# Adjacency transpose reworked to move int8 pairs as two-byte elements, with rows interleaved across tile pairs

A Trainium2 kernel in raw Bass, reviewed for correctness before it was run.

## The reference

~~~python
import numpy as np
import jax
import jax.numpy as jnp
def _softmax(x, axis=-1):
    return jax.nn.softmax(x, axis=axis)
def _gelu(x):
    return jax.nn.gelu(x, approximate=True)
def _silu(x):
    return jax.nn.silu(x)
def _sigmoid(x):
    return jax.nn.sigmoid(x)
def _layernorm(x, axis=-1, eps=1e-5):
    m = jnp.mean(x, axis=axis, keepdims=True)
    v = jnp.var(x, axis=axis, keepdims=True)
    return (x - m) / jnp.sqrt(v + eps)
def _scatter_add(tgt, idx, src, axis=0):
    return tgt.at[idx].add(src)
def _segment_sum(src, seg, n):
    return jax.ops.segment_sum(src, seg, n)
kernel_name = 'mk_adj_resnorm_d1_adj_512_8852c8'
def setup_inputs(seed: int = 0):
    np.random.seed(seed)
    _w = jnp.asarray
    def _rec_inputs():
        import jax
        import jax.numpy as jnp
        _gk = jax.random.key(seed)
        x = -0.000929 + 1 * jax.random.normal(jax.random.fold_in(_gk, 1), (8, 2048, 512), jnp.float32)
        _a = jax.random.bernoulli(jax.random.fold_in(_gk, 2), 0.0078125, (2048, 2048))
        adj = _a.astype(jnp.int32)
        return x, adj
    x, adj = _rec_inputs()
    def _L0_gnn_setup():
        import jax, jax.numpy as jnp
        import numpy as np
        B, K, DIN, DOUT = (32, 64, 512, 512)
        key = jax.random.key(seed)
        k1, k2, k3, k4 = jax.random.split(key, 4)
        x = jax.random.normal(k1, (B, K, DIN), dtype=jnp.float32)
        adj = jax.random.randint(k2, (K, K), 0, 2, dtype=jnp.int32)
        W = jax.random.normal(k3, (DOUT, 2 * DIN), dtype=jnp.float32) * 0.02
        b = jax.random.normal(k4, (DOUT,), dtype=jnp.float32) * 0.02
        return {'x': x, 'adj': adj, 'W': W, 'b': b}
    _L0_gnn_all = _L0_gnn_setup()
    _L0_gnn_in = {k: v for k, v in _L0_gnn_all.items() if k in ('W', 'b', )}
    del _L0_gnn_all
    return {
        "x": x,
        "adj": adj,
        "L0_gnn_W": _L0_gnn_in["W"],
        "L0_gnn_b": _L0_gnn_in["b"],
    }
def reference(x, adj, L0_gnn_W, L0_gnn_b):
    import jax
    import jax.numpy as jnp
    def _L0_gnn_ref(x, adj, W, b):
        import jax, jax.numpy as jnp
        import numpy as np
        B, K, DIN, DOUT = (32, 64, 512, 512)
        Din = x.shape[-1]
        Wi, Wj = (W[:, :Din], W[:, Din:])
        mi = jnp.einsum('bkd,od->bko', x, Wi)
        mj = jnp.einsum('bkd,od->bko', x, Wj)
        a = adj.astype(x.dtype)
        deg = a.sum(axis=1)
        out = deg[None, :, None] * (mi + b) + jnp.einsum('ij,bjo->bio', a, mj)
        return out
    x = _layernorm(x + _L0_gnn_ref(x, adj, L0_gnn_W, L0_gnn_b), axis=-1)
    return x
_drawn_inputs = setup_inputs
def setup_inputs(seed=0):
    import zlib
    import numpy as np
    out = dict(_drawn_inputs(seed))
    spreads = {}
    factors = {}
    for name, (base, spread) in spreads.items():
        noise = np.random.default_rng([zlib.crc32(name.encode()), seed]).standard_normal(out[name].shape)
        drawn = base * np.exp(spread * noise) if base else spread * noise
        out[name] = jnp.asarray(drawn.astype(out[name].dtype))
    for name, factor in factors.items():
        out[name] = (out[name] * factor).astype(out[name].dtype)
    return out
~~~

## The kernel before

This version passed the check below.

~~~python
import concourse.bass as bass
from concourse import mybir
from contextlib import ExitStack
def bass_adj_resnorm(nc, x, adj, W, b, out):
    fp32 = mybir.dt.float32
    fp32r = mybir.dt.float32r
    bf16 = mybir.dt.bfloat16
    i32 = mybir.dt.int32
    u32 = mybir.dt.uint32
    i8 = mybir.dt.int8
    ALU = mybir.AluOpType
    ACT = mybir.ActivationFunctionType
    NB, N, D = x.shape
    DO = W.shape[0]
    P = 128
    NT = N // P
    DK = D // P
    OT = DO // P
    B = 32
    Q = P // B
    GT = 4
    NG = NT // GT
    NP = NT // 2
    HALF = NT // 2
    WARM_UP = 48
    LN = 7
    EPS = 1e-5
    HI_BITS = 0xFFFFF000
    x_pairs = x.rearrange("b (q s p) d -> (b q) p s d", s=2, p=P)
    out_pairs = out.rearrange("b (q s p) d -> (b q) p s d", s=2, p=P)
    adj_tiles = adj.rearrange("(t p) n -> t p n", p=P)
    w_rows = W.rearrange("(t p) d -> p t d", p=P)
    ctx = ExitStack()
    with ctx:
        def sb(name, shape, dt):
            return ctx.enter_context(nc.sbuf_tensor(name, shape, dt))
        def pb(name):
            return ctx.enter_context(nc.psum_tensor(name, [P, 512], fp32))
        def sem(name):
            return ctx.enter_context(nc.semaphore(name))
        adjT8 = sb("adjT8", [P, NT, NT, P], i8)
        adjT = [sb(f"adjT{s}", [P, NT, P], fp32r) for s in range(2)]
        mj_hi = sb("mj_hi", [P, NT, DO], fp32r)
        mj_lo = sb("mj_lo", [P, NT, DO], fp32r)
        r = sb("r", [P, NT, DO], fp32)
        WT = sb("WT", [P, 2 * DK, DO], fp32)
        x_in = [sb(f"x_in{s}", [P, 2, D], fp32) for s in range(2)]
        xT = [sb(f"xT{s}", [P, 2, DK, P], fp32) for s in range(2)]
        mj_top = [sb(f"mj_top{s}", [P, DO], fp32) for s in range(2)]
        stage = sb("stage", [P, OT, 2 * D], fp32)
        adj_in = [stage[:, 2 * s:2 * s + 2, :].rearrange("p t d -> p (t d)").bitcast(i32) for s in range(2)]
        adj_bf = [sb(f"adj_bf{s}", [P, N], bf16) for s in range(2)]
        bias = sb("bias", [P, DO], fp32)
        deg = sb("deg", [P, NT], fp32)
        ident = sb("ident", [P, P], fp32)
        ident_bf = sb("ident_bf", [P, P], bf16)
        stats = sb("stats", [P, 6], fp32)
        mean_var = sb("mean_var", [P, 2], fp32)
        var_eps = sb("var_eps", [P, 1], fp32)
        std = sb("std", [P, 1], fp32)
        inv0 = sb("inv0", [P, 1], fp32)
        newton = sb("newton", [P, 2], fp32)
        inv_std = sb("inv_std", [P, 1], fp32)
        aux_ps = [pb(f"aux_ps{s}") for s in range(2)]
        mj_ps = [pb(f"mj_ps{s}") for s in range(2)]
        mi_ps = [pb(f"mi_ps{s}") for s in range(2)]
        agg_ps = [pb(f"agg_ps{s}") for s in range(2)]
        wT_ps = [agg_ps[0], agg_ps[1], aux_ps[0], aux_ps[1]]
        adjT_ps = [a[:, :].bitcast(bf16) for a in aux_ps]
        x_loaded = [sem(f"x_loaded{s}") for s in range(2)]
        w_loaded = [sem("wi_loaded"), sem("wj_loaded0"), sem("wj_loaded1")]
        b_loaded = sem("b_loaded")
        x0_loaded = sem("x0_loaded")
        xT0_ready = sem("xT0_ready")
        adj_loaded = [sem(f"adj_loaded{s}") for s in range(2)]
        out_stored = sem("out_stored")
        zeroed = sem("zeroed")
        ident_ready = sem("ident_ready")
        wT_in_psum = sem("wT_in_psum")
        wT_ready = sem("wT_ready")
        xT_ready = sem("xT_ready")
        mj_ready = sem("mj_ready")
        mi_ready = sem("mi_ready")
        top_ready = sem("top_ready")
        hi_ready = sem("hi_ready")
        lo_ready = sem("lo_ready")
        r_ready = sem("r_ready")
        adj_cast = sem("adj_cast")
        adjT_in_psum = sem("adjT_in_psum")
        adjT8_ready = sem("adjT8_ready")
        adjT_ready = sem("adjT_ready")
        agg_ready = sem("agg_ready")
        degb_ready = sem("degb_ready")
        sum_ready = sem("sum_ready")
        ln_step = sem("ln_step")
        std_ready = sem("std_ready")
        norm_ready = sem("norm_ready")
        block = ctx.enter_context(nc.Block())
        def over_batches(eng, batch):
            batch(0)
            with eng.Fori(1, NB - 1) as bt:
                batch(bt)
            batch(NB - 1)
        def over_groups(eng, bt, group, last_apart=True):
            first = 0
            if isinstance(bt, int) and bt == 0:
                group(0)
                first = 1
            end = NG - 1 if last_apart else NG
            with eng.Fori(first, end) as g:
                group(g)
            if last_apart:
                group(NG - 1)
        def known(*v):
            return all(isinstance(a, int) for a in v)
        @block.sync
        def _(sp):
            def load_pair(q, slot):
                sp.dma_start(x_in[slot][:, :, :], x_pairs[q]).then_inc(x_loaded[slot], 16)
            def load_next(q, slot):
                sp.wait_ge(r_ready, 2 * (q - 1))
                load_pair(q, slot)
            def load_adj(t, slot):
                sp.wait_ge(adj_cast, t - 1)
                sp.dma_start(adj_in[slot], adj_tiles[t]).then_inc(adj_loaded[slot], 16)
            sp.dma_start(x_in[0][:, 0, :], x_pairs[0][:, 0, :]).then_inc(x0_loaded, 16)
            for h in range(2):
                cols = slice(D + h * D // 2, D + (h + 1) * D // 2)
                sp.dma_start(stage[:, :, cols], w_rows[:, :, cols]).then_inc(w_loaded[1 + h], 16)
            sp.dma_start(x_in[0][:, 1, :], x_pairs[0][:, 1, :]).then_inc(x_loaded[0], 16)
            load_pair(1, 1)
            sp.dma_start(stage[:, :, :D], w_rows[:, :, :D]).then_inc(w_loaded[0], 16)
            sp.dma_start(bias[:, :], b.partition_broadcast(P)).then_inc(b_loaded, 16)
            sp.wait_ge(wT_in_psum, 2 * DK)
            for slot in range(2):
                sp.dma_start(adj_in[slot], adj_tiles[slot]).then_inc(adj_loaded[slot], 16)
            def batch(bt):
                if known(bt) and bt == 0:
                    load_adj(2, 0)
                    load_adj(3, 1)
                    with sp.Fori(1, NG) as g:
                        for s in range(2):
                            load_next(2 * g + s, s)
                            for u in range(2):
                                load_adj(4 * g + 2 * s + u, u)
                else:
                    with sp.Fori(1, NG) as g:
                        for s in range(2):
                            load_next(NP * bt + 2 * g + s, s)
                if not (known(bt) and bt == NB - 1):
                    for s in range(2):
                        load_next(NP * bt + NP + s, s)
                final = known(bt) and bt == NB - 1
                with sp.Fori(0, NP - 1 if final else NP) as k:
                    sp.wait_ge(norm_ready, NT * bt + 2 * k + 2)
                    sp.dma_start(out_pairs[NP * bt + k], r[:, bass.ds(2 * k, 2), :]).then_inc(out_stored, 16)
                if final:
                    for i in range(NT - 2, NT):
                        sp.wait_ge(norm_ready, NT * bt + i + 1)
                        sp.dma_start(out_pairs[NP * NB - 1][:, i % 2, :], r[:, i, :]).then_inc(out_stored, 16)
            over_batches(sp, batch)
            sp.wait_ge(out_stored, 16 * (NP * NB + 1))
        @block.gpsimd
        def _(pool):
            for m in (ident, ident_bf):
                pool.memset(m[:, :], 0.0).then_inc(zeroed, 1)
            pool.wait_ge(zeroed, 2)
            for m in (ident, ident_bf):
                pool.affine_select(out=m[:, :], in_=m[:, :], compare_op=ALU.not_equal, fill=1.0, base=0,
                                   pattern=[[-1, P]], channel_multiplier=1).then_inc(ident_ready, 1)
        @block.tensor
        def _(pe):
            def transpose_w(half):
                for k in range(DK):
                    if k % (DK // 2) == 0 and (half or not k):
                        pe.wait_ge(w_loaded[half + 2 * k // DK], 16)
                    if half == 0:
                        pe.wait_ge(wT_ready, k + 1)
                    for t in range(OT):
                        last = nc.tensor.transpose(wT_ps[k][:, t * P:(t + 1) * P],
                                                   stage[:, t, half * D + k * P:half * D + (k + 1) * P],
                                                   ident[:, :])
                    last.then_inc(wT_in_psum, 1)
            def transpose_adj(t):
                pe.wait_ge(adj_cast, t + 1)
                for h in range(2):
                    if not (known(t) and t == 0):
                        pe.wait_ge(adjT8_ready, 2 * t - 1 + h)
                    for c in range(HALF):
                        j = h * HALF + c
                        last = nc.tensor.transpose(adjT_ps[h][:, c * P:(c + 1) * P],
                                                   adj_bf[t_slot[0]][:, j * P:(j + 1) * P], ident_bf[:, :])
                    last.then_inc(adjT_in_psum, 1)
            t_slot = [0]
            def project(n, u, dst, half, free, ready, wait_free):
                if wait_free:
                    pe.wait_ge(free, n - 1)
                for k in range(DK):
                    last = nc.tensor.matmul(dst[u % 2][:, :], xT[u // 2][:, u % 2, k, :], WT[:, half * DK + k, :],
                                            start=(k == 0), stop=(k == DK - 1))
                last.then_inc(ready, 1)
            def aggregate(bt, i, s, first, wait_free):
                m = NT * bt + i
                if wait_free:
                    pe.wait_ge(sum_ready, m - 1)
                pe.wait_ge(adjT_ready, m + 1)
                if first:
                    pe.wait_ge(hi_ready, NT * bt + NT - 2)
                for j in range(NT):
                    if first and j >= NT - 2:
                        n = NT * bt + j
                        pe.wait_ge(hi_ready, n + 1)
                        pe.wait_ge(lo_ready, n + 1)
                    for part in (mj_hi, mj_lo):
                        last = nc.tensor.matmul(agg_ps[s][:, :], adjT[s][:, j, :], part[:, j, :],
                                                start=(j == 0 and part is mj_hi),
                                                stop=(j == NT - 1 and part is mj_lo))
                last.then_inc(agg_ready, 1)
            def batch(bt):
                zero = known(bt) and bt == 0
                def group(g):
                    start = zero and known(g) and g == 0
                    for u in range(GT):
                        n = NT * bt + GT * g + u
                        if start and u == 0:
                            pe.wait_ge(xT0_ready, 1)
                        elif start and u == 1:
                            pe.wait_ge(xT_ready, 1)
                        elif u % 2 == 0:
                            pe.wait_ge(xT_ready, NP * bt + 2 * g + u // 2 + 1)
                        if start and u == 0:
                            pe.wait_ge(wT_ready, DK)
                        project(n, u, mj_ps, 1, lo_ready, mj_ready, not (start and u < 2))
                        if start and u == 0:
                            transpose_w(0)
                            pe.wait_ge(wT_ready, 2 * DK)
                        project(n, u, mi_ps, 0, r_ready, mi_ready, not (start and u < 2))
                        if zero and not (start and u == 0):
                            t_slot[0] = (u - 1) % 2
                            transpose_adj(GT * g + u - 1)
                over_groups(pe, bt, group, last_apart=False)
                if zero:
                    t_slot[0] = (NT - 1) % 2
                    transpose_adj(NT - 1)
                for i in range(2):
                    aggregate(bt, i, i, i == 0, not (zero))
                with pe.Fori(1, NP) as k:
                    for i in range(2):
                        aggregate(bt, 2 * k + i, i, False, True)
            pe.wait_ge(ident_ready, 2)
            with pe.Fori(0, WARM_UP // 4) as _:
                for _ in range(4):
                    nc.tensor.matmul(mi_ps[0][:, 0:P], ident_bf[:, :], ident_bf[:, :], start=True, stop=True)
            transpose_w(1)
            over_batches(pe, batch)
        @block.scalar
        def _(act):
            def copy_wT(half, k):
                act.wait_ge(wT_in_psum, (1 - half) * DK + k + 1)
                nc.scalar.activation(WT[:, half * DK + k, :], wT_ps[k][:, :], ACT.Copy).then_inc(wT_ready, 1)
            def cast_adj(t, s, wait_free):
                if wait_free:
                    act.wait_ge(adjT_in_psum, 2 * t - 2)
                act.wait_ge(adj_loaded[s], 8 * (t - s) + 16)
                nc.scalar.activation(adj_bf[s][:, :], adj_in[s], ACT.Copy,
                                     accum_out=deg[:, bass.ds(t, 1)]).then_inc(adj_cast, 1)
            def copy_adjT(t):
                for h in range(2):
                    act.wait_ge(adjT_in_psum, 2 * t + h + 1)
                    nc.scalar.activation(
                        adjT8[:, bass.ds(t, 1), h * HALF:(h + 1) * HALF, :].rearrange("p a t i -> p (a t i)"),
                        adjT_ps[h], ACT.Copy).then_inc(adjT8_ready, 1)
            def copy_hi(n, t, s):
                act.wait_ge(top_ready, n + 1)
                nc.scalar.activation(mj_hi[:, bass.ds(t, 1), :].rearrange("p t d -> p (t d)"),
                                     mj_top[s][:, :], ACT.Copy).then_inc(hi_ready, 1)
            def widen_adjT(i, s):
                nc.scalar.activation(adjT[s][:, :, :].rearrange("p t i -> p (t i)"),
                                     adjT8[:, bass.ds(i, 1), :, :].rearrange("p a t i -> p (a t i)"),
                                     ACT.Copy).then_inc(adjT_ready, 1)
            def root(m):
                act.wait_ge(ln_step, LN * m + 3)
                nc.scalar.activation(std[:, :], var_eps[:, :], ACT.Sqrt).then_inc(std_ready, 1)
            def batch(bt):
                zero = known(bt) and bt == 0
                def group(g):
                    start = zero and known(g) and g == 0
                    end = known(g) and g == NG - 1
                    if end:
                        for i in range(2):
                            widen_adjT(i, i)
                    for u in range(GT):
                        n = NT * bt + GT * g + u
                        if zero:
                            cast_adj(GT * g + u, u % 2, not (start and u < 2))
                            if not (start and u == 0):
                                copy_adjT(GT * g + u - 1)
                        copy_hi(n, GT * g + u, u % 2)
                over_groups(act, bt, group)
                if zero:
                    copy_adjT(NT - 1)
                with act.Fori(0, NP - 1) as k:
                    for i in range(2):
                        m = NT * bt + 2 * k + i
                        act.wait_ge(agg_ready, m + 1)
                        widen_adjT(2 * k + i + 2, i)
                        root(m)
                for i in range(2):
                    root(NT * bt + NT - 2 + i)
            for half in (1, 0):
                for k in range(DK):
                    copy_wT(half, k)
            over_batches(act, batch)
        @block.vector
        def _(dve):
            def slot(buf, t):
                return buf[:, bass.ds(t, 1), :].rearrange("p t d -> p (t d)")
            def split_mj(n, t, s, wait_free):
                if wait_free:
                    dve.wait_ge(hi_ready, n - 1)
                dve.wait_ge(mj_ready, n + 1)
                nc.vector.tensor_scalar(mj_top[s][:, :].bitcast(u32), mj_ps[s][:, :].bitcast(u32),
                                        HI_BITS, None, ALU.bitwise_and).then_inc(top_ready, 1)
                dve.wait_ge(top_ready, n + 1)
                nc.vector.tensor_tensor(slot(mj_lo, t), mj_ps[s][:, :], mj_top[s][:, :],
                                        ALU.subtract).then_inc(lo_ready, 1)
            def transpose_pair(q, slot, quadrants, slot_value):
                if quadrants[0] == 0:
                    dve.wait_ge(x_loaded[slot], slot_value)
                for a in quadrants:
                    blocks = x_in[slot][a * B:(a + 1) * B, :, :].rearrange("p s (k g c) -> p s k g c", g=Q, c=B)
                    for g in range(Q):
                        last = nc.vector.transpose(xT[slot][g * B:(g + 1) * B, :, :, a * B:(a + 1) * B],
                                                   blocks[:, :, :, g, :])
                if quadrants[-1] == Q - 1:
                    last.then_inc(xT_ready, 1)
            def residual(n, t, u):
                dve.wait_ge(mi_ready, n + 1)
                nc.vector.scalar_tensor_tensor(slot(r, t), mi_ps[u % 2][:, :], deg[:, bass.ds(t, 1)],
                                               x_in[u // 2][:, u % 2, :], ALU.mult, ALU.add).then_inc(r_ready, 1)
            def normalise(m, i, s):
                nc.vector.scalar_tensor_tensor(slot(r, i), bias[:, :], deg[:, bass.ds(i, 1)], slot(r, i),
                                               ALU.mult, ALU.add).then_inc(degb_ready, 1)
                dve.wait_ge(degb_ready, m + 1)
                dve.wait_ge(agg_ready, m + 1)
                nc.vector.tensor_tensor(slot(r, i), agg_ps[s][:, :], slot(r, i), ALU.add).then_inc(sum_ready, 1)
                dve.drain()
                nc.vector.bn_stats(stats[:, :], slot(r, i)).then_inc(ln_step, 1)
                dve.drain()
                nc.vector.bn_aggr(mean_var[:, :], stats[:, :]).then_inc(ln_step, 1)
                dve.wait_ge(ln_step, LN * m + 2)
                nc.vector.tensor_scalar_add(var_eps[:, :], mean_var[:, 1:2], EPS).then_inc(ln_step, 1)
                dve.wait_ge(std_ready, m + 1)
                nc.vector.reciprocal(inv0[:, :], std[:, :]).then_inc(ln_step, 1)
                dve.wait_ge(ln_step, LN * m + 4)
                nc.vector.scalar_tensor_tensor(newton[:, 0:1], inv0[:, :], var_eps[:, :], inv0[:, :],
                                               ALU.mult, ALU.mult).then_inc(ln_step, 1)
                dve.wait_ge(ln_step, LN * m + 5)
                nc.vector.tensor_scalar(newton[:, 1:2], newton[:, 0:1], -0.5, 1.5,
                                        ALU.mult, ALU.add).then_inc(ln_step, 1)
                dve.wait_ge(ln_step, LN * m + 6)
                nc.vector.tensor_tensor(inv_std[:, :], inv0[:, :], newton[:, 1:2], ALU.mult).then_inc(ln_step, 1)
                dve.wait_ge(ln_step, LN * m + 7)
                nc.vector.tensor_scalar(slot(r, i), slot(r, i), mean_var[:, 0:1], inv_std[:, :],
                                        ALU.subtract, ALU.mult).then_inc(norm_ready, 1)
            def batch(bt):
                zero = known(bt) and bt == 0
                def group(g):
                    start = zero and known(g) and g == 0
                    end = known(g) and g == NG - 1
                    for u in range(GT):
                        t = GT * g + u
                        n = NT * bt + t
                        more = u % 2 == 0 and not (end and u == GT - 2)
                        nxt = (NP * bt + 2 * g + u // 2 + 1, (u // 2 + 1) % 2)
                        nxt_value = 16 * (NG * bt + g + 1 + u // 2)
                        split_mj(n, t, u % 2, not (start and u < 2))
                        if more:
                            transpose_pair(*nxt, range(Q // 2), nxt_value)
                        if start and u == 0:
                            transpose_pair(*nxt, range(Q // 2, Q), nxt_value)
                        if zero:
                            dve.wait_ge(adj_cast, t + 1)
                        elif u == 0:
                            dve.wait_ge(out_stored, 16 * NP * bt)
                        residual(n, t, u)
                        if more and not (start and u == 0):
                            transpose_pair(*nxt, range(Q // 2, Q), nxt_value)
                over_groups(dve, bt, group)
                if zero:
                    dve.wait_ge(b_loaded, 16)
                with dve.Fori(0, NP - 1) as k:
                    for i in range(2):
                        normalise(NT * bt + 2 * k + i, 2 * k + i, i)
                if not (known(bt) and bt == NB - 1):
                    transpose_pair(NP * bt + NP, 0, range(Q), 16 * (NG * bt + NG + 1))
                for i in range(2):
                    normalise(NT * bt + NT - 2 + i, NT - 2 + i, i)
            for tile, loaded, ready in ((0, x0_loaded, xT0_ready), (1, x_loaded[0], xT_ready)):
                dve.wait_ge(loaded, 16)
                for a in range(Q):
                    blocks = x_in[0][a * B:(a + 1) * B, tile, :].rearrange("p (k g c) -> p k g c", g=Q, c=B)
                    for g in range(Q):
                        last = nc.vector.transpose(xT[0][g * B:(g + 1) * B, tile, :, a * B:(a + 1) * B],
                                                   blocks[:, :, g, :])
                last.then_inc(ready, 1)
            over_batches(dve, batch)
def kernel(**inputs):
    import numpy as _np
    import concourse.bacc as _bacc
    from concourse import mybir as _mybir
    from concourse.bass_utils import run_bass_kernel_spmd as _run
    nc = _bacc.Bacc("TRN2", target_bir_lowering=False, num_devices=1)
    arrays, args = {}, []
    for name in ("x", "adj", "L0_gnn_W", "L0_gnn_b"):
        a = _np.ascontiguousarray(inputs[name])
        arrays[f"in_{name}"] = a
        args.append(nc.dram_tensor(f"in_{name}", a.shape, _mybir.dt.from_np(a.dtype), kind="ExternalInput").ap())
    shape = arrays["in_x"].shape
    args.append(nc.dram_tensor("out_0", shape, _mybir.dt.float32, kind="ExternalOutput").ap())
    bass_adj_resnorm(nc, *args)
    r = _run(nc, [arrays], core_ids=[0])
    return r.results[0]["out_0"]
~~~

## The change

The adjacency is cast once to int8, and two neighbouring columns are viewed as one bf16 element. Eight PE transposes per row tile then replace sixteen, and one PSUM bank holds a whole tile. To make the byte pairs fall into the right contraction tiles, rows of x, adj and out are dealt out so that tile 2q+s holds rows 256q+2p+s. ScalarE copies the transposed pairs to `adjT8` as u16, and `widen_adjT` separates the two bytes into the two fp32r tiles of each pair.

~~~diff
--- before.py
+++ after.py
@@ -6,8 +6,9 @@
     fp32r = mybir.dt.float32r
     bf16 = mybir.dt.bfloat16
     i32 = mybir.dt.int32
     u32 = mybir.dt.uint32
+    u16 = mybir.dt.uint16
     i8 = mybir.dt.int8
     ALU = mybir.AluOpType
     ACT = mybir.ActivationFunctionType
     NB, N, D = x.shape
@@ -20,16 +21,15 @@
     Q = P // B
     GT = 4
     NG = NT // GT
     NP = NT // 2
-    HALF = NT // 2
     WARM_UP = 48
     LN = 7
     EPS = 1e-5
     HI_BITS = 0xFFFFF000
-    x_pairs = x.rearrange("b (q s p) d -> (b q) p s d", s=2, p=P)
-    out_pairs = out.rearrange("b (q s p) d -> (b q) p s d", s=2, p=P)
-    adj_tiles = adj.rearrange("(t p) n -> t p n", p=P)
+    x_pairs = x.rearrange("b (q p s) d -> (b q) p s d", s=2, p=P)
+    out_pairs = out.rearrange("b (q p s) d -> (b q) p s d", s=2, p=P)
+    adj_tiles = adj.rearrange("(q p s) n -> q s p n", s=2, p=P)
     w_rows = W.rearrange("(t p) d -> p t d", p=P)
     ctx = ExitStack()
     with ctx:
         def sb(name, shape, dt):
@@ -37,9 +37,9 @@
         def pb(name):
             return ctx.enter_context(nc.psum_tensor(name, [P, 512], fp32))
         def sem(name):
             return ctx.enter_context(nc.semaphore(name))
-        adjT8 = sb("adjT8", [P, NT, NT, P], i8)
+        adjT8 = sb("adjT8", [P, NT, NP * P * 2], i8)
         adjT = [sb(f"adjT{s}", [P, NT, P], fp32r) for s in range(2)]
         mj_hi = sb("mj_hi", [P, NT, DO], fp32r)
         mj_lo = sb("mj_lo", [P, NT, DO], fp32r)
         r = sb("r", [P, NT, DO], fp32)
@@ -48,9 +48,9 @@
         xT = [sb(f"xT{s}", [P, 2, DK, P], fp32) for s in range(2)]
         mj_top = [sb(f"mj_top{s}", [P, DO], fp32) for s in range(2)]
         stage = sb("stage", [P, OT, 2 * D], fp32)
         adj_in = [stage[:, 2 * s:2 * s + 2, :].rearrange("p t d -> p (t d)").bitcast(i32) for s in range(2)]
-        adj_bf = [sb(f"adj_bf{s}", [P, N], bf16) for s in range(2)]
+        adj_i8 = [sb(f"adj_i8{s}", [P, N], i8) for s in range(2)]
         bias = sb("bias", [P, DO], fp32)
         deg = sb("deg", [P, NT], fp32)
         ident = sb("ident", [P, P], fp32)
         ident_bf = sb("ident_bf", [P, P], bf16)
@@ -119,11 +119,11 @@
                 sp.dma_start(x_in[slot][:, :, :], x_pairs[q]).then_inc(x_loaded[slot], 16)
             def load_next(q, slot):
                 sp.wait_ge(r_ready, 2 * (q - 1))
                 load_pair(q, slot)
-            def load_adj(t, slot):
-                sp.wait_ge(adj_cast, t - 1)
-                sp.dma_start(adj_in[slot], adj_tiles[t]).then_inc(adj_loaded[slot], 16)
+            def load_adj(q, slot):
+                sp.wait_ge(adj_cast, 2 * q + slot - 1)
+                sp.dma_start(adj_in[slot], adj_tiles[q, slot]).then_inc(adj_loaded[slot], 16)
             sp.dma_start(x_in[0][:, 0, :], x_pairs[0][:, 0, :]).then_inc(x0_loaded, 16)
             for h in range(2):
                 cols = slice(D + h * D // 2, D + (h + 1) * D // 2)
                 sp.dma_start(stage[:, :, cols], w_rows[:, :, cols]).then_inc(w_loaded[1 + h], 16)
@@ -132,18 +132,18 @@
             sp.dma_start(stage[:, :, :D], w_rows[:, :, :D]).then_inc(w_loaded[0], 16)
             sp.dma_start(bias[:, :], b.partition_broadcast(P)).then_inc(b_loaded, 16)
             sp.wait_ge(wT_in_psum, 2 * DK)
             for slot in range(2):
-                sp.dma_start(adj_in[slot], adj_tiles[slot]).then_inc(adj_loaded[slot], 16)
+                sp.dma_start(adj_in[slot], adj_tiles[0, slot]).then_inc(adj_loaded[slot], 16)
             def batch(bt):
                 if known(bt) and bt == 0:
-                    load_adj(2, 0)
-                    load_adj(3, 1)
+                    load_adj(1, 0)
+                    load_adj(1, 1)
                     with sp.Fori(1, NG) as g:
                         for s in range(2):
                             load_next(2 * g + s, s)
                             for u in range(2):
-                                load_adj(4 * g + 2 * s + u, u)
+                                load_adj(2 * g + s, u)
                 else:
                     with sp.Fori(1, NG) as g:
                         for s in range(2):
                             load_next(NP * bt + 2 * g + s, s)
@@ -180,19 +180,17 @@
                         last = nc.tensor.transpose(wT_ps[k][:, t * P:(t + 1) * P],
                                                    stage[:, t, half * D + k * P:half * D + (k + 1) * P],
                                                    ident[:, :])
                     last.then_inc(wT_in_psum, 1)
-            def transpose_adj(t):
+            def transpose_adj(t, slot, wait_free):
                 pe.wait_ge(adj_cast, t + 1)
-                for h in range(2):
-                    if not (known(t) and t == 0):
-                        pe.wait_ge(adjT8_ready, 2 * t - 1 + h)
-                    for c in range(HALF):
-                        j = h * HALF + c
-                        last = nc.tensor.transpose(adjT_ps[h][:, c * P:(c + 1) * P],
-                                                   adj_bf[t_slot[0]][:, j * P:(j + 1) * P], ident_bf[:, :])
-                    last.then_inc(adjT_in_psum, 1)
-            t_slot = [0]
+                if wait_free:
+                    pe.wait_ge(adjT8_ready, t - 1)
+                for q in range(NP):
+                    last = nc.tensor.transpose(adjT_ps[slot][:, q * P:(q + 1) * P],
+                                               adj_i8[slot][:, :].bitcast(bf16)[:, q * P:(q + 1) * P],
+                                               ident_bf[:, :])
+                last.then_inc(adjT_in_psum, 1)
             def project(n, u, dst, half, free, ready, wait_free):
                 if wait_free:
                     pe.wait_ge(free, n - 1)
                 for k in range(DK):
@@ -235,14 +233,12 @@
                             transpose_w(0)
                             pe.wait_ge(wT_ready, 2 * DK)
                         project(n, u, mi_ps, 0, r_ready, mi_ready, not (start and u < 2))
                         if zero and not (start and u == 0):
-                            t_slot[0] = (u - 1) % 2
-                            transpose_adj(GT * g + u - 1)
+                            transpose_adj(GT * g + u - 1, (u - 1) % 2, not (start and u <= 2))
                 over_groups(pe, bt, group, last_apart=False)
                 if zero:
-                    t_slot[0] = (NT - 1) % 2
-                    transpose_adj(NT - 1)
+                    transpose_adj(NT - 1, (NT - 1) % 2, True)
                 for i in range(2):
                     aggregate(bt, i, i, i == 0, not (zero))
                 with pe.Fori(1, NP) as k:
                     for i in range(2):
@@ -259,25 +255,23 @@
                 act.wait_ge(wT_in_psum, (1 - half) * DK + k + 1)
                 nc.scalar.activation(WT[:, half * DK + k, :], wT_ps[k][:, :], ACT.Copy).then_inc(wT_ready, 1)
             def cast_adj(t, s, wait_free):
                 if wait_free:
-                    act.wait_ge(adjT_in_psum, 2 * t - 2)
+                    act.wait_ge(adjT_in_psum, t - 1)
                 act.wait_ge(adj_loaded[s], 8 * (t - s) + 16)
-                nc.scalar.activation(adj_bf[s][:, :], adj_in[s], ACT.Copy,
+                nc.scalar.activation(adj_i8[s][:, :], adj_in[s], ACT.Copy,
                                      accum_out=deg[:, bass.ds(t, 1)]).then_inc(adj_cast, 1)
-            def copy_adjT(t):
-                for h in range(2):
-                    act.wait_ge(adjT_in_psum, 2 * t + h + 1)
-                    nc.scalar.activation(
-                        adjT8[:, bass.ds(t, 1), h * HALF:(h + 1) * HALF, :].rearrange("p a t i -> p (a t i)"),
-                        adjT_ps[h], ACT.Copy).then_inc(adjT8_ready, 1)
+            def copy_adjT(t, slot):
+                act.wait_ge(adjT_in_psum, t + 1)
+                nc.scalar.activation(adjT8[:, bass.ds(t, 1), :].rearrange("p a n -> p (a n)").bitcast(u16),
+                                     adjT_ps[slot].bitcast(u16), ACT.Copy).then_inc(adjT8_ready, 1)
             def copy_hi(n, t, s):
                 act.wait_ge(top_ready, n + 1)
                 nc.scalar.activation(mj_hi[:, bass.ds(t, 1), :].rearrange("p t d -> p (t d)"),
                                      mj_top[s][:, :], ACT.Copy).then_inc(hi_ready, 1)
             def widen_adjT(i, s):
-                nc.scalar.activation(adjT[s][:, :, :].rearrange("p t i -> p (t i)"),
-                                     adjT8[:, bass.ds(i, 1), :, :].rearrange("p a t i -> p (a t i)"),
+                nc.scalar.activation(adjT[s][:, :, :].rearrange("p (q s) i -> p q s i", s=2),
+                                     adjT8[:, bass.ds(i, 1), :].rearrange("p a (q i s) -> p (a q) s i", s=2, i=P),
                                      ACT.Copy).then_inc(adjT_ready, 1)
             def root(m):
                 act.wait_ge(ln_step, LN * m + 3)
                 nc.scalar.activation(std[:, :], var_eps[:, :], ACT.Sqrt).then_inc(std_ready, 1)
@@ -293,13 +287,13 @@
                         n = NT * bt + GT * g + u
                         if zero:
                             cast_adj(GT * g + u, u % 2, not (start and u < 2))
                             if not (start and u == 0):
-                                copy_adjT(GT * g + u - 1)
+                                copy_adjT(GT * g + u - 1, (u - 1) % 2)
                         copy_hi(n, GT * g + u, u % 2)
                 over_groups(act, bt, group)
                 if zero:
-                    copy_adjT(NT - 1)
+                    copy_adjT(NT - 1, (NT - 1) % 2)
                 with act.Fori(0, NP - 1) as k:
                     for i in range(2):
                         m = NT * bt + 2 * k + i
                         act.wait_ge(agg_ready, m + 1)
~~~

## The check

The check is the build for the chip, then a run in the instruction-level simulator with its race detector on. The run must end, and the outputs must be finite and agree with the reference within bounds. The ways it can end:

A. it passes
B. a data race: two accesses to the same memory (SBUF, PSUM or DRAM) that nothing orders, a PSUM bank conflict among them
C. a semaphore race: a wait that different increments can meet, or an increment or clear that is not ordered with a wait and can change what the wait sees
D. deadlock or hang: instructions wait on each other for ever, whether the build finds the cycle, the simulator stops, or the run times out
E. NaN or inf turns up in an output or on the way
F. wrong values: finite, but they differ from the reference by more than the check allows
G. a read of memory that was never written or still holds another tile's data, or an access out of bounds
H. the build refuses the kernel: no space, an operand or instruction that the hardware rules do not allow, or a check of the builder such as low-precision accumulation
I. the chip stops the program with an error

## The review, before the run

**Layout.** Tile t = 2q+s, partition p now holds row 256q+2p+s, for x, adj and out alike.
- In `adj_i8[slot]`, bf16 element 128q+m holds columns 256q+2m (low byte) and 256q+2m+1.
- The transpose puts that pair at `adjT_ps[slot][m, 128q+p]`.
- The u16 copy keeps the order, so byte 256q+2p+s' of `adjT8[m, t]` is adj[row(t,p), 256q+2m+s'].
- `"p a (q i s) -> p (a q) s i"` reads it with strides 256, 1, 2 into `adjT[s][:, 2q+s', p]`.
- `mj_hi[:, j]` with j = 2q+s' holds row 256q+2m+s' on partition m, so the contraction matches.
- `deg`, `r`, `residual` and both store paths use the same row order. Final tiles 14 and 15 go to s = 0 and 1.

**adj_in.** `load_adj(2 * g + s, u)` is tile 4g+2s+u and waits `2 * q + slot - 1` = t-1, so cast t-2 is done. `cast_adj` waits 8(t-s)+16 on `adj_loaded[s]`. Both are unchanged in value.

**adj_i8.** ACT writes it and PE reads it.
- Transpose t waits `adj_cast >= t+1`.
- Cast t waits `adjT_in_psum >= t - 1`. With one increment per tile, that means transposes 0..t-2 are finished, including the last user of this slot.

**aux_ps banks.** Eight 128-column bf16 transposes fill 2048 bytes, exactly one bank.
- Transpose t waits `adjT8_ready >= t - 1`, so copy t-2 has left the bank.
- Tiles 0 and 1 skip this wait (`start and u <= 2`). They follow PE's `wait_ge(wT_ready, 2 * DK)`, so the weight copies out of these banks are done.
- Slot `(u - 1) % 2` equals t % 2, also at u = 0, where t = 4g-1 is odd.
- ACT reads one bank while PE fills the other.

**Deadlock.** At step t ACT does cast t, copy t-1, `copy_hi`. PE does both projections, then transpose t-1. Cast t needs PE step t-1. Copy t-1 needs PE step t, which needs only cast t-1 and copy t-3 from this chain. DVE's `residual(t)` needs cast t, which ACT issues before it waits for PE step t. No cycle. Tile 15 is transposed and copied after the groups on both engines.

**adjT8 on one engine.** `widen_adjT(0)` and `(1)` run in the last group, far behind their copies. Copy 15 precedes widen 15 with many `root` waits on DVE steps between them. That ordering is the old one.

**Space and access patterns.** `adj_i8` halves the old buffer. `widen_adjT` has three free dimensions and equal shapes on both sides. The transpose has bf16 input, identity and output, as before. The Trainium skill's PSUM page wants even, word-aligned runs for two-byte transposes; runs of 128 at offsets of 256 bytes meet that.

**Cast with accumulation.** The output is now i8, but `accum_out` is still the fp32 `deg`. Sums average about 16, so they are exact.

**Bit patterns through PE.** This deserves the least trust. The pairs are 0x0000, 0x0001, 0x0100 and 0x0101.
- 0x0100 and 0x0101 are tiny normal bf16 numbers; none is NaN or inf.
- 0x0001 is a bf16 subnormal. If the transpose flushed it, almost every edge in an even column would vanish and values would be wrong.
- The skill's PSUM page says transposes write the input dtype uncast. Even as an fp32 product with the identity, 2^-133 survives unless subnormals are flushed.

**u16 copy.** ACT reads 0, 1, 256 and 257 and converts through fp32, which is exact. The PSUM side is only a read, which the skill's PSUM page allows at any dtype; the two-byte write goes to SBUF.

**Dynamic bitcast.** `adjT8[:, bass.ds(t, 1), :]...bitcast(u16)` changes element size on a slice whose offset is a register value inside `Fori`. The offset t·2048 bytes must become t·1024 elements. The old code had no size-changing bitcast on a dynamic slice, so a refusal is possible. The offset is even and the run is contiguous, so nothing in the code makes it illegal.

Chances: A 76%, B 2%, C 1%, D 1%, E 1%, F 8%, G 1%, H 9%, I 1%.
Forecast: A.

## The result

The version passed the check.

## Why

The pass rests on three things: one row permutation used everywhere, semaphore counts rescaled to one increment per tile, and byte pairs that cross PE and ScalarE unchanged.

**Layout.** The new rearranges of x, adj and out deal rows the same way, so tile 2q+s, partition p, is row 256q+2p+s. A bf16 element of `adj_i8` holds two neighbouring columns. Its transpose therefore lands on the partition where `mj_hi` and `mj_lo` hold those two rows, in tiles 2q and 2q+1. `"p a (q i s) -> p (a q) s i"` in `widen_adjT` reads each byte at stride 2 and sends it to its own tile. Leaving x on the old `"(q s p)"` order would pair the byte lanes with the wrong rows of `mj` and give finite wrong values (not run).

**adj_i8.** Cast t overwrites the slot of transpose t-2 and waits with `act.wait_ge(adjT_in_psum, t - 1)`. The waits of `copy_adjT(t-2)`, earlier in ScalarE's program, already ask for the same value. The old `2 * t - 2` would have been fatal, because `adjT_in_psum` now rises once per tile. Cast 3 would ask for four transposes, while transpose 3 waits for `adj_cast` to reach 4, which cast 3 itself supplies (not run).

**aux_ps.** Eight transposes of 128 two-byte elements fill 2048 bytes, one bank.
- Transpose t waits `adjT8_ready >= t - 1`, so copy t-2 has left the bank.
- `adj_cast >= t + 1` leans the same way, since ScalarE issues copy t-2 before cast t.
- Tiles 0 and 1 skip the first wait. They run after `pe.wait_ge(wT_ready, 2 * DK)`, so the weight copies have left both banks.

**Copy before widen.** No wait names the copies of tiles 14 and 15, but a chain covers them. `root(0)` comes after `copy_adjT(15)` on ScalarE. VectorE's first `sum_ready` for a later tile follows that `std_ready`, PE waits on `sum_ready`, and ScalarE waits on `agg_ready` before it widens tile 14 or 15. The chain relies on ScalarE finishing its instructions in order.

**Bit patterns.** Only 0x0000, 0x0001, 0x0100 and 0x0101 occur. None is NaN or inf. 0x0001 is a bf16 subnormal and stands for an edge in an even column with none beside it. At an edge density of 1/128 that is nearly every even-column edge. Had the simulator flushed it, about half the aggregation would have been lost, so the agreement with the reference shows that it survived there. The u16 copy handles at most 257, exact in fp32.

**Build.** The size-changing bitcast on the dynamic slice of `adjT8` was accepted.

The pass does not show whether the simulator moves transposed elements as raw bits or as a product that keeps subnormals. No run without one of the waits is shown, so which of them are redundant is argued from the code alone.

## On a chip

The subnormal pattern 0x0001 passing through a PE transpose is the open point. The Trainium skill's PSUM page says transposes write the input dtype uncast and that aligned even runs land at their own addresses, but nothing shown measures a subnormal bf16 on trn2. The ScalarE cast to i8 with `accum_out` into fp32 was also exercised only in the simulator.

## The review in hindsight

The forecast was right. The deciding steps were carrying an adjacency byte from its column through the transpose, the u16 copy and the stride-2 read to the matching row of `mj_hi`, and recounting `adjT_in_psum` and `adjT8_ready` at one increment per tile. It also picked the right place to distrust, the subnormal 0x0001, and worked out that flushing it would show as wrong values.

One argument was left thin. For `adjT8` it said copy 15 precedes widen 15 with "many `root` waits" between them and that the ordering "is the old one", without following a semaphore from one to the other. The chain through `std_ready`, `sum_ready` and `agg_ready` does close it. For tile 14 the support did change: the old second-half wait for tile 15 asked for 30 copies, all of tiles 0 to 14, while the new wait asks for 14, tiles 0 to 13. That was harmless here because the same chain covers tile 14.

## What to carry to other kernels

When a change merges two increments into one, recompute every wait on that semaphore from the new count; a wait left at the old scale can ask for an increment that comes after it. When narrow data is packed and moved as a wider float dtype, list the bit patterns that can occur and check for NaN, inf and subnormals at each engine it crosses. When packing forces a row permutation, follow one element from input to output and see that every tensor sharing the index uses the same permutation.
